# A change to a kernel

A Trainium2 kernel in Tile for eight cores. Each change is traced through the code before it is run; then its result is given, and at the end why.

## The inputs

From the reference program:

~~~python
kernel_name = 'mk_conv_preact_d2_conv_nchw512_9f81dd'
~~~

The reference program's inputs, by name, type and shape, before any split over the cores:

~~~text
x: bfloat16 [8, 512, 64, 64]
L0_conv_Wq: bfloat16 [512, 512]
L0_conv_bq: bfloat16 [512]
L0_conv_Wk: bfloat16 [512, 512]
L0_conv_bk: bfloat16 [512]
L0_conv_Wv: bfloat16 [512, 512]
L0_conv_bv: bfloat16 [512]
L1_conv_norm_g: bfloat16 [512]
L1_conv_norm_b: bfloat16 [512]
L1_conv_in_proj_w: bfloat16 [512, 128]
L1_conv_conv_w: bfloat16 [256, 4]
L1_conv_conv_b: bfloat16 [256]
L1_conv_x_proj_w: bfloat16 [40, 256]
L1_conv_dt_proj_w: bfloat16 [256, 8]
L1_conv_dt_proj_b: bfloat16 [256]
L1_conv_A_log: bfloat16 [256, 16]
L1_conv_D_param: bfloat16 [256]
L1_conv_out_proj_w: bfloat16 [128, 256]
L1_conv_proj_w: bfloat16 [512, 512]
L1_conv_proj_b: bfloat16 [512]
L1_conv_skip_scale: bfloat16 [1]
~~~

## The kernel

This version passes the check below. Parts that the changes do not touch are left out, as marked.

~~~python
from contextlib import ExitStack
import concourse.bass as bass
import concourse.tile as tile
from concourse import mybir
from concourse.libnrt import PhysicalAddress, get_dma_mask_from_physical
from concourse.replica_groups import logical_to_physical_core_id
F = mybir.ActivationFunctionType
ALU = mybir.AluOpType
AX = mybir.AxisListType
f32 = mybir.dt.float32
bf = mybir.dt.bfloat16
ET = mybir.EngineType
N_CORES = 8
C = 512
NC4 = 4
L = 4096
TM = 1024
NBLK = L // TM
STEPS = []
for _b in range(NBLK):
    for _c in range(NC4):
        if (_b, _c) in ((0, 0), (NBLK - 1, NC4 - 1)):
            STEPS += [(_b, _c, 0, 512), (_b, _c, 512, 512)]
        else:
            STEPS.append((_b, _c, 0, TM))
NK = len(STEPS)
FIN = [(b, 0, TM) for b in range(NBLK - 1)] + [(NBLK - 1, 0, 512), (NBLK - 1, 512, 512)]
NFIN = len(FIN)
DH = 2
S = 16
CS = [2, 4, 6, 12]
NCS = len(CS)
GROUPS = [list(range(N_CORES))]
def input_shard_spec():
    return {"x": (("core_a", "core_b", "hbm"), None, None, None)}
def kernel(tc: tile.TileContext, ins: dict, outs: list) -> None:
    nc = tc.nc
    out = outs[0]
    with ExitStack() as ctx:
        ctx.enter_context(nc.allow_low_precision(reason="bf16 operands, fp32 accumulation"))
        ctx.enter_context(nc.allow_non_contiguous_dma(reason="small parameter columns"))
        _body(nc, tc, ins, out, ctx)
def _body(nc, tc, ins, out, ctx):
    const = ctx.enter_context(tc.tile_pool(name="const", bufs=1))
    dram = ctx.enter_context(tc.tile_pool(name="dram", bufs=1, space=bass.MemoryType.DRAM))
    psm = ctx.enter_context(tc.tile_pool(name="psm", bufs=2, space=bass.MemoryType.PSUM))
    every = [
        dram.tile([N_CORES, 128, NC4 * FIN[b][2]], bf, name=f"every{b}", tag=f"every{b}") for b in range(NFIN)
    ]
    cc = ctx.enter_context(
        tc.collective(replica_groups=GROUPS, shared_outs=[e[:] for e in every], sems=NFIN + 1, alternate_barrier_sems=True)
    )
    ctx.enter_context(tc.manual_schedule())
    def P1(shape, dt, name):
        return const.tile(shape, dt, name=name, tag=name)
    def misc():
        return psm.tile([128, 512], f32, name="m", tag="m")
    pro = ctx.enter_context(ExitStack())
    prs = pro.enter_context(tc.tile_pool(name="pro", bufs=1))
    prp = pro.enter_context(tc.tile_pool(name="prp", bufs=1, space=bass.MemoryType.PSUM))
    def Q(shape, dt, name):
        return prs.tile(shape, dt, name=name, tag=name)
    x_sb = Q([128, NC4, L], bf, "x_sb")
    x0 = P1([128, NC4, 512], bf, "x0")
    xin = ins["x"].rearrange("o (c p) h w -> p (o c) (h w)", p=128)
    for c in range(NC4):
        nc.sync.dma_start(out=x_sb[:, c], in_=xin[:, c])
    pid = nc.sync.partition_id()
    wq = Q([128, 4, 512], bf, "wq")
    wk = Q([128, 4, 512], bf, "wk")
    wv = Q([128, 4, 512], bf, "wv")
    ipw = Q([128, 4, 128], bf, "ipw")
    for t_, k_ in ((wq, "L0_conv_Wq"), (wk, "L0_conv_Wk")):
        nc.sync.dma_start(out=t_[:], in_=ins[k_].rearrange("(n p) k -> p n k", p=128))
    bq_b = P1([128, 4], bf, "bq_b")
    nc.sync.dma_start(out=bq_b[:], in_=ins["L0_conv_bq"].rearrange("(n p) -> p n", p=128))
    nc.sync.dma_start(out=wv[:], in_=ins["L0_conv_Wv"].rearrange("(n p) k -> p n k", p=128))
    nc.sync.dma_start(out=ipw[:], in_=ins["L1_conv_in_proj_w"].rearrange("(n p) k -> p n k", p=128))
    xpw = Q([40, 256], bf, "xpw")
    nc.sync.dma_start(out=xpw[:], in_=ins["L1_conv_x_proj_w"][:, :])
    dpw = Q([128, 2, 8], bf, "dpw")
    nc.sync.dma_start(out=dpw[:], in_=ins["L1_conv_dt_proj_w"].rearrange("(n p) k -> p n k", p=128))
    opw = Q([128, 256], bf, "opw")
    nc.sync.dma_start(out=opw[:], in_=ins["L1_conv_out_proj_w"][:, :])
    ident = P1([128, 128], bf, "ident")
    nc.gpsimd.memset(ident[:], 0.0)
    nc.gpsimd.affine_select(
        out=ident[:], in_=ident[:], compare_op=ALU.not_equal, fill=1.0,
        base=0, pattern=[[-1, 128]], channel_multiplier=1,
    )
    grp = P1([128, 128], f32, "grp")
    nc.gpsimd.memset(grp[:], 1.0 / (16.0 * L))
    g3 = grp[:].rearrange("p (a b) -> p a b", b=16)
    nc.gpsimd.affine_select(
        out=g3, in_=g3, compare_op=ALU.is_ge, fill=0.0,
        base=0, pattern=[[-16, 8], [0, 16]], channel_multiplier=1,
    )
    nc.gpsimd.affine_select(
        out=g3, in_=g3, compare_op=ALU.is_ge, fill=0.0,
        base=15, pattern=[[16, 8], [0, 16]], channel_multiplier=-1,
    )
    ones_c = P1([128, 128], bf, "ones_c")
    nc.vector.memset(ones_c[:], 1.0 / C)
    dummy = P1([128, 1], f32, "dummy")
    nc.vector.memset(dummy[:], 1.0)
    ztile = Q([128, 1024], bf, "ztile")
    nc.gpsimd.memset(ztile[:], 0.0)
    def col(name, n, src):
        raw = P1([128, n], bf, name + "_r")
        nc.sync.dma_start(out=raw[:], in_=src.rearrange("(n p) -> p n", p=128))
        o = P1([128, n], f32, name)
        return o, raw
    cols = {}
    for nm, n, k_ in (
        ("bv16", 4, "L0_conv_bv"), ("norm_g", 4, "L1_conv_norm_g"), ("norm_b", 4, "L1_conv_norm_b"),
        ("conv_b", 2, "L1_conv_conv_b"), ("dt_b", 2, "L1_conv_dt_proj_b"), ("dparam", 2, "L1_conv_D_param"),
        ("proj_b", 4, "L1_conv_proj_b"),
    ):
        cols[nm] = col(nm, n, ins[k_])
    conv_wr = P1([128, 2, 4], bf, "conv_wr")
    nc.sync.dma_start(out=conv_wr[:], in_=ins["L1_conv_conv_w"].rearrange("(n p) k -> p n k", p=128))
    alog = P1([128, 2, S], bf, "alog")
    nc.sync.dma_start(out=alog[:], in_=ins["L1_conv_A_log"].rearrange("(n p) k -> p n k", p=128))
    skip_r = P1([128, 1], bf, "skip_r")
    nc.sync.dma_start(out=skip_r[:], in_=ins["L1_conv_skip_scale"].rearrange("(a b) -> a b", b=1).broadcast_to([128, 1]))
    nc.sync.dma_start(out=x0[:], in_=xin[:, :, 0:512])
    dgb = []
    for i in range(2):
        d = dram.tile([4, 128, 128 * S], bf, name=f"dgb{i}", tag=f"dgb{i}")
        for tt in range(4):
            nc.sync.dma_start(
                out=d[tt].rearrange("p (a f) -> p a f", a=2), in_=ztile[:].unsqueeze(1).broadcast_to([128, 2, 1024])
            )
        dgb.append(d)
    norm_g, norm_b, conv_b, dt_b, dparam, proj_b, bv16 = (
        cols[k_][0] for k_ in ("norm_g", "norm_b", "conv_b", "dt_b", "dparam", "proj_b", "bv16")
    )
    conv_w = P1([128, 2, 4], f32, "conv_w")
    skip_f = P1([128, 1], f32, "skip_f")
    A_neg = P1([128, 2, S], f32, "A_neg")
    skI = P1([128, 128], bf, "skI")
    dI = P1([128, 2, 128], bf, "dI")
    w_xi = P1([128, 4, 2, 128], bf, "w_xi")
    w_z = P1([128, 2, 128], bf, "w_z")
    w_xpA = P1([128, 2, 24], bf, "w_xpA")
    w_xpB = P1([128, 2, S + NCS], bf, "w_xpB")
    w_dt = P1([8, 256], bf, "w_dt")
    w_o = P1([128, 2, 128], bf, "w_o")
    w_p = P1([128, 4, 512], bf, "w_p")
    bias_o = P1([128, 4], f32, "bias_o")
    o_bf = P1([128, 4, 256], bf, "o_bf")
    r2 = P1([128, 4], f32, "r2")
    q2 = P1([128, 4], f32, "q2")
    nc.gpsimd.tensor_scalar(bv16[:], cols["bv16"][1][:], 16.0, None, ALU.mult)
    for nm in ("norm_g", "norm_b", "conv_b", "dt_b", "dparam", "proj_b"):
# ... lines 156 to 167 left out
    def wtp(dst, src, rows, eng):
        ps = prp.tile([128, 1024], bf, name="wt", tag="wt", bufs=2)
        w = src[0].shape[0]
        for i, s_ in enumerate(src):
            nc.tensor.transpose(ps[:rows, i * w : (i + 1) * w], s_, ident[:w, :w])
        p = ps[:rows, : len(src) * w]
        if eng == "a":
            nc.scalar.copy(dst, p)
        else:
            nc.vector.tensor_copy(dst, p)
# ... lines 178 to 180 left out
    xavp = [prp.tile([128, 2, 256], f32, name=f"xav{i}", tag=f"xav{i}", bufs=1) for i in range(2)]
    xsp = prp.tile([128, 2, 256], f32, name="xsp", tag="xsp", bufs=1)
    def xav_mm(c):
        v = x_sb[:, c].rearrange("p (a i w j) -> p a i w j", a=16, i=4, w=16)
        o = xavp[c // 2][:, c % 2].rearrange("p (a w) -> p a w", w=16)
        for i in range(4):
            for j in range(4):
                nc.tensor.matmul(o, ident[:], v[:, :, i, :, j], start=(i == 0 and j == 0), stop=(i == 3 and j == 3))
    def xs_mm(c):
        v = x_sb[:, c].rearrange("p (n k) -> p n k", k=16)
        for k in range(16):
            nc.tensor.matmul(xsp[:, c - 2], ident[:], v[:, :, k], start=(k == 0), stop=(k == 15))
    st3 = Q([128, 2], f32, "st3")
    HL = L // 2
# ... lines 195 to 212 left out
    def group_norm_coeffs(stats, r, q, nm):
        ps = misc()
        nc.tensor.matmul(ps[:, 0:8], grp[:], stats[:].rearrange("p c k -> p (c k)"), start=True, stop=True)
        mv = Q([128, 4, 2], f32, "mv" + nm)
        nc.vector.tensor_copy(mv[:].rearrange("p c k -> p (c k)"), ps[:, 0:8])
        va = Q([128, 4], f32, "va" + nm)
        nc.vector.tensor_tensor(va[:], mv[:, :, 0], mv[:, :, 0], ALU.mult)
        nc.vector.tensor_tensor(va[:], mv[:, :, 1], va[:], ALU.subtract)
        nc.vector.tensor_scalar(va[:], va[:], 0.0, 1e-5, ALU.max, ALU.add)
        nc.scalar.activation(r[:], va[:], F.Abs_reciprocal_sqrt)
        nc.vector.scalar_tensor_tensor(q[:], mv[:, :, 0], -1.0, r[:], ALU.mult, ALU.mult)
# ... lines 224 to 230 left out
    G = Q([128, 4, 512], bf, "G")
    for ci in range(4):
        ps = misc()
# ... lines 234 to 237 left out
    ps = misc()
# ... lines 239 to 246 left out
    RT = Q([128, 4, 256], bf, "RT")
    for ci in range(4):
        ps = misc()
# ... lines 250 to 257 left out
    V = Q([128, 2, 512], bf, "V")
    AT = Q([128, 2, 256], bf, "AT")
# ... lines 260 to 264 left out
        ps = misc()
# ... lines 266 to 280 left out
    for m in range(2):
        ps = prp.tile([128, 512], f32, name="wt", tag="wt", bufs=2)
# ... lines 283 to 297 left out
        ps = misc()
# ... lines 299 to 309 left out
    for h in range(2):
        ps = prp.tile([128, 1024], bf, name="wt", tag="wt", bufs=2)
# ... lines 312 to 321 left out
class _Act:
    FREE = (F.Identity, F.Copy, F.Square)
    def __init__(self, nc):
        self.nc, self.t, self.table = nc, 0.0, None
    def cost(self, out, func):
        n = 1
        for s_ in out.shape[1:]:
            n *= s_
        c = 0.19 + n * 0.00084
        if func not in self.FREE and func != self.table:
            c += 1.28
        return c
    def activation(self, out, in_, func, **kw):
        self.t += self.cost(out, func)
        if func not in self.FREE:
            self.table = func
        return self.nc.scalar.activation(out, in_, func, **kw)
    def copy(self, out, in_):
        self.t += self.cost(out, F.Copy)
        return self.nc.scalar.copy(out, in_)
def _main(nc, tc, ctx, out, g):
    sc = _Act(nc)
    x0, xin, ident, ones_c, dummy = g["x0"], g["xin"], g["ident"], g["ones_c"], g["dummy"]
    norm_g, norm_b, conv_b, dt_b = g["norm_g"], g["norm_b"], g["conv_b"], g["dt_b"]
    A_neg, skI, dI = g["A_neg"], g["skI"], g["dI"]
    w_xi, w_z, w_xpA, w_xpB, w_dt, w_o, w_p = (g[k] for k in ("w_xi", "w_z", "w_xpA", "w_xpB", "w_dt", "w_o", "w_p"))
    bias_o, o_bf, r2, q2, psm, const = (g[k] for k in ("bias_o", "o_bf", "r2", "q2", "psm", "const"))
    every, cc, pid, dgb = g["every"], g["cc"], g["pid"], g["dgb"]
    UN = DH * S
    NU = NK * UN
    DA_BUFS = 7
    Y_LAG = 4
    CB_AHEAD = 3
    work = ctx.enter_context(tc.tile_pool(name="work", bufs=2))
    psu = ctx.enter_context(tc.tile_pool(name="psu", bufs=2, space=bass.MemoryType.PSUM))
    psy = ctx.enter_context(tc.tile_pool(name="psy", bufs=1, space=bass.MemoryType.PSUM))
    drs = ctx.enter_context(tc.tile_pool(name="drs", bufs=2, space=bass.MemoryType.DRAM))
    def misc():
        return psm.tile([128, 512], f32, name="m", tag="m")
    def miscb():
        return psm.tile([128, 1024], bf, name="mb", tag="m")
    def W(shape, dt, tag, bufs=2):
        return work.tile(shape, dt, name=tag, tag=tag, bufs=bufs)
    negI = const.tile([128, 128], bf, name="negI", tag="negI")
    nc.gpsimd.tensor_scalar(negI[:], ident[:], -1.0, None, ALU.mult)
    hstate = const.tile([128, NC4 * UN], bf, name="hstate", tag="hstate")
    dga, dgc = [], []
    rs, bo, proj_b, ins = g["rs"], g["bo"], g["proj_b"], g["ins"]
    pbox = W([128, NC4 * TM], bf, "ym", 1)
    pw = pbox[:, 0:2048].rearrange("p (n k) -> p n k", k=512)
    g_row, b_row, jb = (pbox[:, 2048 + i * 512 : 2560 + i * 512] for i in range(3))
    xbox1 = W([128, NC4, TM], bf, "xr", 1)
    pg = xbox1[:, :, 512:1024]
    nc.sync.dma_start(out=pw, in_=ins["L1_conv_proj_w"].rearrange("(n p) k -> p n k", p=128))
    nc.sync.dma_start(out=g_row, in_=ins["L1_conv_norm_g"].rearrange("(a b) -> a b", a=1).broadcast_to([128, 512]))
    nc.sync.dma_start(out=b_row, in_=ins["L1_conv_norm_b"].rearrange("(a b) -> a b", a=1).broadcast_to([128, 512]))
    def fold_proj():
        for oi in range(4):
            nc.vector.scalar_tensor_tensor(pg[:, oi], pw[:, oi], 1.0, g_row, ALU.mult, ALU.mult, accum_out=rs[:, oi : oi + 1])
        for oi in range(4):
            nc.vector.scalar_tensor_tensor(jb, pw[:, oi], 1.0, b_row, ALU.mult, ALU.mult, accum_out=bo[:, oi : oi + 1])
        nc.vector.tensor_tensor(bias_o[:], bo[:], proj_b[:], ALU.add)
        nc.vector.tensor_scalar(rs[:], rs[:], 1.0 / C, None, ALU.mult)
        for oi in range(4):
            nc.vector.tensor_scalar(pg[:, oi], pg[:, oi], rs[:, oi : oi + 1], None, ALU.subtract)
    wps = {}
    def wp_p(j):
        ps = wps[j] = miscb()
        for i in range(4):
            nc.tensor.transpose(ps[:, i * 128 : (i + 1) * 128], pg[:, i, j * 128 : (j + 1) * 128], ident[:])
    def wp_a(j):
        sc.copy(w_p[:, j], wps.pop(j)[:, :512])
    zbox = W([128, 8, 64, NCS], bf, "dgC")
    ztile = zbox[:].rearrange("p t i s -> p (t i s)")[:, :TM]
    nc.gpsimd.memset(ztile, 0.0)
    for i in range(2):
        dga.append(g["dram"].tile([8, 128, 64 * S], bf, name=f"dga{i}", tag=f"dga{i}"))
        dgc.append(g["dram"].tile([8, 128, 64 * NCS], bf, name=f"dgc{i}", tag=f"dgc{i}"))
    def dga_zero(i, q):
        nc.sync.dma_start(
            out=dga[i][2 * q : 2 * q + 2].rearrange("t p f -> p t f"), in_=ztile.unsqueeze(1).broadcast_to([128, 2, TM])
        )
    def dgc_zero(i, q):
        nc.sync.dma_start(
            out=dgc[i][4 * q : 4 * q + 4].rearrange("t p f -> p t f"),
            in_=ztile[:, : 64 * NCS].unsqueeze(1).broadcast_to([128, 4, 64 * NCS]),
        )
    HS = [slice(j * 512, (j + 1) * 512) for j in range(2)]
    hooks = {}
    def at(n, f, *a):
        hooks.setdefault(n, []).append((f, a))
    def run_now(seq):
        for _, f, a in sorted(seq, key=lambda e: e[0]):
            f(*a)
    xn_t, st, ymt = {}, {}, {}
    soft = set()
    def stats_tasks(src, off, TL, need_mu, base, t_sq, add, first=False, b=None):
        nj = TL // 512
        b = {} if b is None else b
        HS = [slice(off + j * 512, off + (j + 1) * 512) for j in range(nj)]
        def sq(j):
            s = W([128, NC4, 512], bf, "t4", 1)
            if first:
                for c in range(NC4):
                    nc.vector.tensor_tensor(s[:, c], src()[:, c, HS[j]], src()[:, c, HS[j]], ALU.mult)
            else:
                sc.activation(s[:], src()[:, :, HS[j]], F.Square)
            b["sq"] = s
        def pm(j):
            p = misc()
            for c in range(NC4):
                nc.tensor.matmul(p[:], ones_c[:], src()[:, c, HS[j]], start=(c == 0), stop=(c == 3))
            b["pm"] = p
        def m2(j):
            if "va" not in b:
                b["va"] = W([128, TM], f32, "va", 1)
                b["rstd"] = W([128, TM], bf, "rstd", 1)
                if need_mu:
                    b["mu"] = W([128, TM], bf, "mu", 1)
            sc.activation(b["va"][:, HS[j]], b["pm"][:], F.Square)
            if need_mu:
                sc.copy(b["mu"][:, HS[j]], b["pm"][:])
        def pq(j):
            p = misc()
            for c in range(NC4):
                nc.tensor.matmul(p[:], ones_c[:], b["sq"][:, c], start=(c == 0), stop=(c == 3))
            b["pq"] = p
        def va(j):
            v = b["va"][:, HS[j]]
            nc.vector.scalar_tensor_tensor(v, b["pq"][:], 1e-5, v, ALU.add, ALU.subtract)
        def rsq():
            sc.activation(b["rstd"][:, off : off + TL], b["va"][:, off : off + TL], F.Abs_reciprocal_sqrt)
            if first == 2:
                sc.activation(dummy[:], dummy[:], F.Silu)
        for j in range(nj):
            t = base[j] if isinstance(base, tuple) else base + 2 * j
            add(t, sq, j)
            add(t, pm, j)
            add(t + 1, m2, j)
            add(t + 1, pq, j)
            add(t + (2 if first else 3), va, j)
        add(max(t_sq, t + (3 if first else 4)), rsq)
        return b
    def ln_in_tasks(blk, off, TL, box, t_h, t_st, t_sq, t_nm, add, first=0, add_rest=None, rest=None, spread=False):
        t0 = TM * blk + off
        nj = TL // 512
        xs = slice(off, off + TL)
        HS = [slice(off + j * 512, off + (j + 1) * 512) for j in range(nj)]
        def xload():
            if blk == 0:
                box["x", off] = xbox1
                nc.sync.dma_start(out=xbox1[:, :, 0:TL], in_=xin[:, :, t0 : t0 + TL])
                return
            box["x", off] = W([128, NC4, TL], bf, "xr", 1)
            nc.sync.dma_start(out=box["x", off][:], in_=xin[:, :, t0 : t0 + TL])
        if t0 == 0:
            box["x", off] = x0
        else:
            add(t_h - 4, xload)
        def hp(c, j):
            if "hb" not in box:
                box["hb"] = W([128, NC4, TM], bf, "hb", 1)
            ps = misc()
            a = t0 + j * 512
            nc.tensor.matmul(ps[:], ident[:], box["x", off][:, c, j * 512 : j * 512 + 512], start=True, stop=False)
            ob = o_bf[:, c, a // 16 : a // 16 + 32].unsqueeze(2).broadcast_to([128, 32, 16])
            nc.tensor.matmul(ps[:].rearrange("p (a b) -> p a b", b=16), ident[:], ob, start=False, stop=True)
            box[c, j] = ps
        def ha(c, j):
            sc.activation(box["hb"][:, c, HS[j]], box.pop((c, j))[:], F.Identity, bias=q2[:, c : c + 1], scale=r2[:, c : c + 1])
        for c in range(NC4):
            for j in range(nj):
                t = t_h + ((8, 14, 9, 15, 12, 16, 13, 17)[c * nj + j] if spread else c)
                add(t, hp, c, j)
            for j in range(nj):
                t = t_h + ((8, 14, 9, 15, 12, 16, 13, 17)[c * nj + j] if spread else c)
                add(t + 1, ha, c, j)
        b = stats_tasks(lambda: box["hb"], off, TL, True, t_st, t_sq, add, first, b=box)
        def norm(c):
            if off == 0:
# ... lines 502 to 506 left out
            d = box["hb"][:, c, xs]
            if spread and c == 0:
                nc.vector.tensor_tensor(b["mu"][:, xs], b["mu"][:, xs], b["rstd"][:, xs], ALU.mult)
            if not spread:
                nc.vector.tensor_tensor(d, d, b["mu"][:, xs], ALU.subtract)
            nc.vector.tensor_tensor(d, d, b["rstd"][:, xs], ALU.mult)
        def xnp(c, j):
            ps = box["n", c, j] = misc()
            nc.tensor.matmul(ps[:], ident[:], box["hb"][:, c, HS[j]], start=True, stop=False)
            nc.tensor.matmul(ps[:], negI[:], b["mu"][:, HS[j]], start=False, stop=True)
        def xnq(c, j):
            o = 3 + off + j * 512
            sc.activation(
                xn_t[blk, c][:, o : o + 512], box.pop(("n", c, j))[:], F.Identity,
                bias=norm_b[:, c : c + 1], scale=norm_g[:, c : c + 1],
            )
        def xna(c):
            sc.activation(
                xn_t[blk, c][:, 3 + off : 3 + off + TL], box["hb"][:, c, xs], F.Identity,
                bias=norm_b[:, c : c + 1], scale=norm_g[:, c : c + 1],
            )
        for c in range(NC4):
            ad, t = (add, t_nm) if c == 0 or add_rest is None else (add_rest, 0)
            dl = rest[c] if rest and c else (0, 10, 25, 33)[c] if spread else c
            ad(t + dl, norm, c)
            if spread:
                for j in range(nj):
                    ad(t + dl + 1 + j, xnp, c, j)
                    ad(t + dl + 2 + j, xnq, c, j)
            else:
                ad(t + dl + 1, xna, c)
    def stage_a_tasks(k, w, add):
        blk, c, off, TL = STEPS[k]
        cur = STEPS[k - 1][3] if k else 512
        nj = TL // 512
        wide = TL == 512
        NT = 4 if wide else 8
        dg = (dgb if wide else dga)[k % 2]
        d = {}
        st[k] = d
        ps_ = {}
        def alloc():
            d["xc"] = W([128, DH, TL], bf, "xc")
            d["zs"] = W([128, DH, TL], bf, "zs")
            d["dt"] = W([128, DH, TL], bf, "dt")
            d["dtxT"] = W([128, NT, 256], bf, "dtxT")
            d["diag"] = W([128, NT, 128 if wide else 64, S], bf, "diag")
            if not wide:
                d["dgC"] = W([128, NT, 64, NCS], bf, "dgC")
            d["cd"] = drs.tile([S, TL], bf, name="cd", tag="cd", bufs=2)
            d["xn"] = xn_t[blk, c]
        def s1p(h, j, z):
            ps = misc()
            xn = d["xn"]
            if z:
                nc.tensor.matmul(ps[:], w_z[:, h], xn[:, off + 3 + j * 512 : off + 515 + j * 512], start=True, stop=True)
            else:
                for tap in range(4):
                    nc.tensor.matmul(ps[:], w_xi[:, tap, h], xn[:, off + tap + j * 512 : off + tap + j * 512 + 512], start=(tap == 0), stop=(tap == 3))
            ps_[h, j, z] = ps
        def s1a(h, j, z):
            ps = ps_.pop((h, j, z))
            if z:
                sc.activation(d["zs"][:, h, HS[j]], ps[:], F.Silu)
            else:
                sc.activation(d["xc"][:, h, HS[j]], ps[:], F.Silu, bias=conv_b[:, h : h + 1])
        order = [(h, j, zz) for j in range(nj) for h in range(DH) for zz in range(2)]
        if k == 0:
            order = [(h, 0, zz) for zz in range(2) for h in range(DH)]
        no = len(order)
        add(w, alloc)
        add(w, s1p, *order[0])
        add(w, s1p, *order[1])
        nw = no // 2
        if k == 0:
            add(w + 1, s1a, *order[0])
            add(w + 1, s1a, *order[1])
            add(w + 1.6, s1p, *order[2])
            add(w + 1.7, s1p, *order[3])
            add(w + 1.8, s1a, *order[2])
            add(w + 2, s1a, *order[3])
        else:
            for i, o in enumerate(order):
                add(w + 1 + i // 2, s1a, *o)
                if i + 2 < no:
                    add(w + 1 + i // 2, s1p, *order[i + 2])
        def rp(j):
            if j == 0:
                d["rows"] = W([24, TL], bf, "rows", 1)
            ps = misc()
            for h in range(DH):
                nc.tensor.matmul(ps[:24], w_xpA[:, h], d["xc"][:, h, HS[j]], start=(h == 0), stop=(h == 1))
            ps_["r", j] = ps
        def ra(j):
            sc.copy(d["rows"][:, HS[j]], ps_.pop(("r", j))[:24])
        def cdd():
            nc.sync.dma_start(out=d["cd"][:], in_=d["rows"][8:24])
        def bp():
            ps = misc()
            SW = S if wide else S + NCS
            for tt in range(NT):
                for q in range(1 if wide else 2):
                    if wide:
                        sl, o = slice(tt * 128, tt * 128 + 128), ps[:, tt * SW : (tt + 1) * SW]
                    else:
                        sl, o = slice(q * 512 + tt * 64, q * 512 + tt * 64 + 64), ps[q * 64 : q * 64 + 64, tt * SW : (tt + 1) * SW]
                    for h in range(DH):
                        nc.tensor.matmul(o, d["xc"][:, h, sl], w_xpB[:, h, 0:SW], start=(h == 0), stop=(h == 1))
            ps_["b"] = ps
        def ba():
            SW = S if wide else S + NCS
            d["bT"] = W([128, NT, SW], bf, "bT", 1)
            sc.copy(d["bT"][:].rearrange("p t s -> p (t s)"), ps_.pop("b")[:, : NT * SW])
        def dgw():
            P = 128 if wide else 64
            for q in range(128 // P):
                v = dg[:, q * P : (q + 1) * P, 0:S]
                ap = [list(a) for a in v.ap]
                dst = bass.AP(v.tensor, v.offset, [[P * S + S, P], ap[0], [1, S]])
                nc.sync.dma_start(out=dst, in_=d["bT"][q * P : (q + 1) * P, :, 0:S])
                if not wide:
                    v = dgc[k % 2][:, q * P : (q + 1) * P, 0:NCS]
                    ap = [list(a) for a in v.ap]
                    dst = bass.AP(v.tensor, v.offset, [[P * NCS + NCS, P], ap[0], [1, NCS]])
                    nc.sync.dma_start(out=dst, in_=d["bT"][q * P : (q + 1) * P, :, S:])
        def dgcr():
            nc.sync.dma_start(
                out=d["dgC"][:].rearrange("p t i s -> p t (i s)"), in_=dgc[k % 2][:].rearrange("t p f -> p t f")
            )
        def dgr(tt):
            nc.sync.dma_start(out=d["diag"][:, tt], in_=dg[tt].rearrange("p (i s) -> p i s", s=S))
        def dgx(tt, eng):
            eng.tensor_tensor(
                d["diag"][:, tt], ident[:].unsqueeze(2).broadcast_to([128, 128, S]),
                d["bT"][:, tt].unsqueeze(1).broadcast_to([128, 128, S]), ALU.mult,
            )
        w2 = w + nw + 1
        if k == 0:
            w2 = w + 1.5
            add(w2, rp, 0)
            add(w2 + 0.15, ra, 0)
            add(w2 + 0.4, bp)
            add(w2 + 0.6, ba)
            add(w2 + 0.6, cdd)
            add(w2 + 0.6, dgw)
            add(w2 + 2.1, dgx, 2, nc.gpsimd)
            add(w2 + 2.1, dgx, 0, nc.vector)
            add(w2 + 2.2, dgr, 3)
        else:
            for j in range(nj):
                add(w2, rp, j)
                add(w2 + 1, ra, j)
            add(w2 + 1, bp)
            add(w2 + 2, ba)
            add(w2 + 2, cdd)
            add(w2 + 3, dgw)
            for tt in range(NT):
                add(w2 + 5 + tt, dgr, tt)
            if not wide:
                add(w2 + 9, dgcr)
        def dp(h, j):
            ps = misc()
            nc.tensor.matmul(ps[:], w_dt[:, h * 128 : (h + 1) * 128], d["rows"][0:8, HS[j]], start=True, stop=True)
            ps_["d", h, j] = ps
        def da(h, j):
            sc.activation(d["dt"][:, h, HS[j]], ps_.pop(("d", h, j))[:], F.Softplus, bias=dt_b[:, h : h + 1])
        w3 = w2 + (3 if cur == 512 else 5)
        if k == 0:
            add(w3 + 2, lambda: sc.activation(dummy[:], dummy[:], F.Exp))
            add(w3 + 5.1, dgx, 1, nc.vector)
        od = [(h, j) for h in range(DH) for j in range(nj)]
        add(w3, dp, *od[0])
        add(w3, dp, *od[1])
        for o in od[:2]:
            add(w3 + 1, da, *o)
        for o in od[2:]:
            add(w3 + 2, dp, *o)
        for o in od[2:]:
            add(w3 + 2, da, *o)
        pe_ = nc.gpsimd if cur == 1024 else nc.vector
        def dx():
            d["dtx"] = W([128, DH, TL], bf, "t4", 1)
            for h in range(DH):
                pe_.tensor_tensor(d["dtx"][:, h], d["dt"][:, h], d["xc"][:, h], ALU.mult)
        def a0c():
            d["dt0"] = W([128, DH], f32, "dt0", 2)
            nc.gpsimd.tensor_copy(d["dt0"][:], d["dt"][:, :, 0])
        def a0e():
            d["a0"] = W([128, DH, S], f32, "a0", 2)
            for h in range(DH):
                sc.activation(d["a0"][:, h], A_neg[:, h], F.Exp, scale=d["dt0"][:, h : h + 1])
        def a0m(h):
            d["c0", h] = W([128, S], bf, f"c0{h}", 2)
            nc.gpsimd.tensor_tensor(
                d["c0", h][:], d["a0"][:, h], hstate[:, c * UN + h * S : c * UN + (h + 1) * S], ALU.mult
            )
        if blk > 0 or off > 0:
            add(w3 + 3, a0c)
            add(w3 + 5, a0e)
            add(w3 + 6, a0m, 0)
            add(k * UN + 4 if off > 0 else w3 + 6, a0m, 1)
        def tpp(tg):
            ps = miscb()
            for i in range(4):
                tt = tg * 4 + i
                for h in range(DH):
                    o = slice(i * 256 + h * 128, i * 256 + h * 128 + 128)
                    if wide:
# ... lines 715 to 720 left out
        def tpa(tg):
            sc.copy(d["dtxT"][:, tg * 4 : tg * 4 + 4].rearrange("p t d -> p (t d)"), ps_.pop(("t", tg))[:])
# ... lines 723 to 729 left out
    def info(n):
        k, i = divmod(n, UN)
        h, s = divmod(i, S)
        return k, i, h, s, STEPS[k][3]
    def cont(k):
        return STEPS[k][0] > 0 or STEPS[k][2] > 0
    def exp_u(n):
        k, i, h, s, TL = info(n)
        t = W([128, TM], f32, "dA", DA_BUFS)
        sc.activation(t[:, :TL], st[k]["dt"][:, h], F.Exp, scale=A_neg[:, h, s : s + 1])
        dA[n] = t
    def cb_u(n):
        k, i, h, s, TL = info(n)
        t = W([128, TM], bf, "cb", 5)
        nc.sync.dma_start(out=t[:, :TL], in_=st[k]["cd"][s : s + 1, :].broadcast_to([128, TL]))
        cb[n] = t
    def mm_u(n):
        k, i, h, s, TL = info(n)
        d = st[k]
        t = psu.tile([128, TM], f32, name="u", tag="u")
        hs = slice(h * 128, (h + 1) * 128)
        if TL == 512:
            for tt in range(4):
                f0 = tt == 0 and cont(k)
                nc.tensor.matmul(t[:, tt * 128 : tt * 128 + 128], d["dtxT"][:, tt, hs], d["diag"][:, tt, :, s], start=True, stop=not f0)
                if f0:
                    nc.tensor.matmul(t[:, 0:1], ident[:], d["c0", h][:, s : s + 1], start=False, stop=True)
        else:
            for tt in range(8):
                for q in range(2):
                    r = slice(q * 64, q * 64 + 64)
                    o = q * 512 + tt * 64
                    f0 = o == 0 and cont(k)
                    nc.tensor.matmul(t[:, o : o + 64], d["dtxT"][r, tt, hs], d["diag"][r, tt, :, s], start=True, stop=not f0)
                    if f0:
                        nc.tensor.matmul(t[:, 0:1], ident[:], d["c0", h][:, s : s + 1], start=False, stop=True)
        u[n] = t
    def scan_u(n):
        k, i, h, s, TL = info(n)
        t = W([128, TM], bf, "hh", 5)
        nc.vector.tensor_tensor_scan(t[:, :TL], dA.pop(n)[:, :TL], u.pop(n)[:, :TL], 0.0, ALU.mult, ALU.add)
        hh[n] = t
    def is_c(n):
        k, i, h, s, TL = info(n)
        skip = {0: (12, 18, 20, 22, 28), 1: (12, 22, 28), 2: (4, 12, 20, 22, 28), 3: (12, 22, 28)}[STEPS[k][1]]
        return TL == 1024 and s in CS and i not in skip
    def tp_c(n):
        ps = miscb()
        for tt in range(8):
            for q in range(2):
                sl = hh[n][:, q * 512 + tt * 64 : q * 512 + tt * 64 + 64]
                nc.tensor.transpose(ps[q * 64 : q * 64 + 64, tt * 128 : tt * 128 + 128], sl, ident[:])
        cps[n] = ps
    def cp_c(n):
        t = W([128, 8, 128], bf, "hT", 2)
        sc.copy(t[:].rearrange("p t d -> p (t d)"), cps.pop(n)[:])
        z[n] = t
    def z_u(n):
        k, i, h, s, TL = info(n)
        blk, c, off, _ = STEPS[k]
        if not is_c(n):
            t = W([128, TM], bf, "z", 6)
            e = nc.vector if n in (NU - 6, NU - 4, NU - 2, NU - 1) else nc.gpsimd
            e.tensor_tensor(t[:, :TL], hh[n][:, :TL], cb.pop(n)[:, :TL], ALU.mult)
            z[n] = t
        if blk * TM + off + TL < L:
            idx = c * UN + i
            nc.sync.dma_start(out=hstate[:, idx : idx + 1], in_=hh[n][:, TL - 1 : TL])
    def y_u(n):
        k, i, h, s, TL = info(n)
        if s == 0:
            ybox[0] = psy.tile([128, TM], f32, name="y", tag="y")
        y = ybox[0]
        zz = z.pop(n)
# ... lines 804 to 814 left out
    def ycopy(k, h):
        TL = STEPS[k][3]
        if h == 0:
            st[k]["yg"] = W([128, DH, TL], bf, "yg", 1)
        sc.copy(st[k]["yg"][:, h], ybox[0][:, :TL])
    def gate(k, h):
        v = st[k]["yg"][:, h]
        e = nc.gpsimd if STEPS[k][3] == TM and (h == 0 or STEPS[k + 1][3] == TM) else nc.vector
        e.tensor_tensor(v, v, st[k]["zs"][:, h], ALU.mult)
    def op_p(k, j):
        blk, c, off, _ = STEPS[k]
        d = st[k]
        ps = misc()
        for h in range(DH):
            nc.tensor.matmul(ps[:], w_o[:, h], d["yg"][:, h, HS[j]], start=(h == 0), stop=False)
        nc.tensor.matmul(ps[:], skI[:], d["xn"][:, off + 3 + j * 512 : off + 515 + j * 512], start=False, stop=True)
        d["op", j] = ps
    def op_a(k, j):
        blk, c, off, _ = STEPS[k]
        if blk not in ymt:
            ymt[blk] = W([128, NC4, TM], bf, "ym", 1)
        sc.copy(ymt[blk][:, c, off + j * 512 : off + j * 512 + 512], st[k].pop(("op", j))[:])
    def final_x(box, blk):
        box["x"] = W([128, NC4, TM], bf, "xr", 1)
        nc.sync.dma_start(out=box["x"][:], in_=xin[:, :, blk * TM : (blk + 1) * TM])
    def final_tasks(fi, xbox, t_st, t_sq, t_nm, t_pr, t_send, t_out, add, pieces, sp=1):
        blk, off, TL = FIN[fi]
        t0 = blk * TM + off
        nj = TL // 512
        box = {}
        xs = slice(off, off + TL)
        HX = [slice(off + j * 512, off + (j + 1) * 512) for j in range(nj)]
        last = fi == NFIN - 1
        b = {} if last else stats_tasks(lambda: ymt[blk], off, TL, False, t_st, t_sq, add, False)
        def norm(c):
            v = ymt[blk][:, c, xs]
            nc.vector.tensor_tensor(v, v, b["rstd"][:, xs], ALU.mult)
# ... lines 852 to 869 left out
        def pa(o, j):
            sc.activation(box["osb"][:, o, HS[j]], box.pop((o, j))[:], F.Identity, bias=bias_o[:, o : o + 1])
        if last:
# ... lines 873 to 880 left out
            def xop(o):
                ps = box[o] = misc()
                a = t0
                nc.tensor.matmul(ps[:], ident[:], xbox["x"][:, o, xs], start=True, stop=False)
                ob = o_bf[:, o, a // 16 : a // 16 + 32].unsqueeze(2).broadcast_to([128, 32, 16])
                nc.tensor.matmul(ps[:].rearrange("p (a b) -> p a b", b=16), ident[:], ob, start=False, stop=True)
            def xoa(o):
                sc.activation(xo[:, o], box.pop(o)[:], F.Identity, bias=bias_o[:, o : o + 1])
            def sq3():
                sc.activation(sq[:, 0:3], ym[:, 0:3, xs], F.Square)
            def st3():
                for nm, v in (("m", lambda c: ym[:, c, xs]), ("q", lambda c: sq[:, c])):
                    p = stp[nm] = misc()
                    for c in range(3):
                        nc.tensor.matmul(p[:], ones_c[:], v(c), start=(c == 0), stop=False)
            def pj3(o):
                if o % 2 == 0:
                    pj["t"] = psu.tile([128, TM], f32, name="u", tag="u")
                pj[o] = pj["t"][:, (o % 2) * 512 : (o % 2) * 512 + 512]
                for c in range(3):
                    nc.tensor.matmul(pj[o], w_p[:, c, o * 128 : (o + 1) * 128], ym[:, c, xs], start=(c == 0), stop=False)
            def pj4(o):
                nc.tensor.matmul(pj[o], w_p[:, 3, o * 128 : (o + 1) * 128], ym[:, 3, xs], start=False, stop=True)
            def rest():
# ... lines 905 to 907 left out
                op = psy.tile([128, TM], f32, name="y", tag="y")[:, :TL]
# ... lines 909 to 946 left out
        od = out.rearrange("r (c p) h w -> r c p (h w)", p=128)
        def send(pi, c0, c1, parts=1, last=True):
            osb = box["osb"]
            recv = cc.sems[fi + pi]
# ... lines 951 to 966 left out
        def put(rc):
            with tc.If(pid == 0):
                for r, c0, c1 in rc:
                    nc.sync.dma_start(
                        out=od[r, c0:c1, :, t0 : t0 + TL].rearrange("c p t -> p c t"),
                        in_=every[fi][r][:, c0 * TL : c1 * TL].rearrange("p (c t) -> p c t", t=TL),
                    )
        if pieces == 1:
            if TL == TM:
                for i, t in enumerate(t_send):
                    add(t, send, 0, i, i + 1, NC4, i == NC4 - 1)
            else:
# ... lines 979 to 982 left out
            else:
                for i in range(0, 32, 2):
                    j = i // 2
                    add(t_out + (2 * j if j < 6 else UN - 21 + 2 * j), put, allp[i : i + 2])
        else:
            h = NC4 // pieces
            for p in range(pieces):
                box["send", p] = lambda p=p: send(p, p * h, (p + 1) * h)
                box["put", p] = lambda p=p: put([(r, p * h, (p + 1) * h) for r in range(N_CORES)])
        return box
    dA, cb, u, hh, z, cps, ybox = {}, {}, {}, {}, {}, {}, [None]
    pre = []
    def eadd(n, f, *a):
        pre.append((n, f, a))
    box0 = {}
    ln_in_tasks(0, 0, 512, box0, 0, 5, 9, 11, eadd, 2, at, (0, 18, 34, 64))
    stage_a_tasks(0, 20, eadd)
    eadd(20.9, fold_proj)
    def pe_warm():
        ps = misc()
        for _ in range(8):
            nc.tensor.matmul(ps[:], ident[:], x0[:, 0], start=True, stop=True)
    eadd(8, pe_warm)
    for j in range(4):
        at(2 * UN + 1 + 2 * j, wp_p, j)
        at(2 * UN + 2 + 2 * j, wp_a, j)
    ln_in_tasks(0, 512, 512, box0, 0, 5, 8, 9, lambda n, f, *a: (at if n >= 0 else eadd)(n, f, *a), 1, at, (0, 20, 37, 67))
    run_now(pre)
    for i in range(2):
        for q in range(4):
            at(i * 24 + 8 + q * 3, dga_zero, i, q)
        for q in range(2):
            at(i * 24 + 20 + q * 3, dgc_zero, i, q)
    noexp = set()
    SIL = 12
    for k in range(NK):
        blk, c, off, TL = STEPS[k]
        o = k * UN
        if k > 0:
            nj = STEPS[k - 1][3] // 512
            q = 2 if nj == 1 else 0
            at(o + 6 - q // 2, gate, k - 1, 1)
            for j in range(nj):
                at(o + 8 - q, op_p, k - 1, j)
                at(o + 9 - q, op_a, k - 1, j)
        at(o + (21 if TL == TM else 24), gate, k, 0)
        if c == 0 and blk > 0:
            final_tasks(blk - 1, {}, o + 10, o + 17, o + 18, o + 17, (o + 28, o + 33, o + 37, o + 41), o + UN + 10, at, 1, (2, 8, 10, 13, 15, 17, 19, 21))
        if k == NK - 1:
            xlast = {}
            final_tasks(NFIN - 2, xlast, o + 8, o + 12, o + 13, o + 13, o + 22, o + 29, at, 1, 2)
            flast = []
            at(o + 21, lambda: flast.append(final_tasks(NFIN - 1, xlast, o + 22, 0, 0, 0, 0, 0, at, 2)))
        if c == 1 and blk + 1 < NBLK:
            ln_in_tasks(blk + 1, 0, TM, {}, o + 18, (o + UN + 1, o + UN + 5), o + UN + 23, o + UN + 25, at, spread=True)
        if k + 1 < NK:
            noexp.update(stage_a_tasks(k + 1, o + SIL, at))
    for n in range(CB_AHEAD):
        cb_u(n)
# ... lines 1042 to 1046 left out
    sc.t = 0.0
    for n in range(NU + Y_LAG + 2):
        TL = info(min(n, NU - 1))[4]
        dur = 2.25 if TL == 1024 else 1.18
        slot_end = max(slot_end, fin.get(n, 0.0)) + dur
        sc.t = max(sc.t, slot_end - dur)
# ... lines 1053 to 1092 left out
~~~

## The check

Each version is built for the chip and then run in the instruction-level simulator with its race detector on. The run must end, and the outputs must be finite and agree with the reference within bounds. A version can fail by a data race, a semaphore race, a deadlock, NaN or inf, wrong values, a read of memory that it has not written, or a refusal by the build. The simulator fills memory that was never written with NaN and refuses most reads of bytes that still belong to an earlier tile. Tile gives a tile its slot at its first write; tiles of one tag take their slots in the order in which the code first writes them, while other ready work may be reordered; a deadlock over slots is found when the kernel is built.

## Change 1, to the kernel above

~~~diff
--- before.py
+++ after.py
@@ -19,7 +19,7 @@
 STEPS = []
 for _b in range(NBLK):
     for _c in range(NC4):
-        if (_b, _c) in ((0, 0), (NBLK - 1, NC4 - 1)):
+        if (_b, _c) == (NBLK - 1, NC4 - 1):
             STEPS += [(_b, _c, 0, 512), (_b, _c, 512, 512)]
         else:
             STEPS.append((_b, _c, 0, TM))
@@ -61,7 +61,8 @@
     def Q(shape, dt, name):
         return prs.tile(shape, dt, name=name, tag=name)
     x_sb = Q([128, NC4, L], bf, "x_sb")
-    x0 = P1([128, NC4, 512], bf, "x0")
+    pg = P1([128, 4, 512], bf, "pg")
+    half = P1([128, 64], bf, "half")
     xin = ins["x"].rearrange("o (c p) h w -> p (o c) (h w)", p=128)
     for c in range(NC4):
         nc.sync.dma_start(out=x_sb[:, c], in_=xin[:, c])
@@ -72,7 +73,7 @@
     ipw = Q([128, 4, 128], bf, "ipw")
     for t_, k_ in ((wq, "L0_conv_Wq"), (wk, "L0_conv_Wk")):
         nc.sync.dma_start(out=t_[:], in_=ins[k_].rearrange("(n p) k -> p n k", p=128))
-    bq_b = P1([128, 4], bf, "bq_b")
+    bq_b = Q([128, 4], bf, "bq_b")
     nc.sync.dma_start(out=bq_b[:], in_=ins["L0_conv_bq"].rearrange("(n p) -> p n", p=128))
     nc.sync.dma_start(out=wv[:], in_=ins["L0_conv_Wv"].rearrange("(n p) k -> p n k", p=128))
     nc.sync.dma_start(out=ipw[:], in_=ins["L1_conv_in_proj_w"].rearrange("(n p) k -> p n k", p=128))
@@ -88,6 +89,7 @@
         out=ident[:], in_=ident[:], compare_op=ALU.not_equal, fill=1.0,
         base=0, pattern=[[-1, 128]], channel_multiplier=1,
     )
+    nc.gpsimd.tensor_tensor(half[:], ident[:, 0:64], ident[:, 64:128], ALU.add)
     grp = P1([128, 128], f32, "grp")
     nc.gpsimd.memset(grp[:], 1.0 / (16.0 * L))
     g3 = grp[:].rearrange("p (a b) -> p a b", b=16)
@@ -106,7 +108,7 @@
     ztile = Q([128, 1024], bf, "ztile")
     nc.gpsimd.memset(ztile[:], 0.0)
     def col(name, n, src):
-        raw = P1([128, n], bf, name + "_r")
+        raw = Q([128, n], bf, name + "_r")
         nc.sync.dma_start(out=raw[:], in_=src.rearrange("(n p) -> p n", p=128))
         o = P1([128, n], f32, name)
         return o, raw
@@ -117,13 +119,12 @@
         ("proj_b", 4, "L1_conv_proj_b"),
     ):
         cols[nm] = col(nm, n, ins[k_])
-    conv_wr = P1([128, 2, 4], bf, "conv_wr")
+    conv_wr = Q([128, 2, 4], bf, "conv_wr")
     nc.sync.dma_start(out=conv_wr[:], in_=ins["L1_conv_conv_w"].rearrange("(n p) k -> p n k", p=128))
-    alog = P1([128, 2, S], bf, "alog")
+    alog = Q([128, 2, S], bf, "alog")
     nc.sync.dma_start(out=alog[:], in_=ins["L1_conv_A_log"].rearrange("(n p) k -> p n k", p=128))
-    skip_r = P1([128, 1], bf, "skip_r")
+    skip_r = Q([128, 1], bf, "skip_r")
     nc.sync.dma_start(out=skip_r[:], in_=ins["L1_conv_skip_scale"].rearrange("(a b) -> a b", b=1).broadcast_to([128, 1]))
-    nc.sync.dma_start(out=x0[:], in_=xin[:, :, 0:512])
     dgb = []
     for i in range(2):
         d = dram.tile([4, 128, 128 * S], bf, name=f"dgb{i}", tag=f"dgb{i}")
@@ -341,7 +342,7 @@
         return self.nc.scalar.copy(out, in_)
 def _main(nc, tc, ctx, out, g):
     sc = _Act(nc)
-    x0, xin, ident, ones_c, dummy = g["x0"], g["xin"], g["ident"], g["ones_c"], g["dummy"]
+    pg, half, xin, ident, ones_c, dummy = g["pg"], g["half"], g["xin"], g["ident"], g["ones_c"], g["dummy"]
     norm_g, norm_b, conv_b, dt_b = g["norm_g"], g["norm_b"], g["conv_b"], g["dt_b"]
     A_neg, skI, dI = g["A_neg"], g["skI"], g["dI"]
     w_xi, w_z, w_xpA, w_xpB, w_dt, w_o, w_p = (g[k] for k in ("w_xi", "w_z", "w_xpA", "w_xpB", "w_dt", "w_o", "w_p"))
@@ -371,7 +372,7 @@
     pw = pbox[:, 0:2048].rearrange("p (n k) -> p n k", k=512)
     g_row, b_row, jb = (pbox[:, 2048 + i * 512 : 2560 + i * 512] for i in range(3))
     xbox1 = W([128, NC4, TM], bf, "xr", 1)
-    pg = xbox1[:, :, 512:1024]
+    nc.sync.dma_start(out=xbox1[:], in_=xin[:, :, 0:TM])
     nc.sync.dma_start(out=pw, in_=ins["L1_conv_proj_w"].rearrange("(n p) k -> p n k", p=128))
     nc.sync.dma_start(out=g_row, in_=ins["L1_conv_norm_g"].rearrange("(a b) -> a b", a=1).broadcast_to([128, 512]))
     nc.sync.dma_start(out=b_row, in_=ins["L1_conv_norm_b"].rearrange("(a b) -> a b", a=1).broadcast_to([128, 512]))
@@ -413,6 +414,8 @@
     def run_now(seq):
         for _, f, a in sorted(seq, key=lambda e: e[0]):
             f(*a)
+    noexp = set()
+    SIL = 12
     xn_t, st, ymt = {}, {}, {}
     soft = set()
     def stats_tasks(src, off, TL, need_mu, base, t_sq, add, first=False, b=None):
@@ -468,14 +471,10 @@
         xs = slice(off, off + TL)
         HS = [slice(off + j * 512, off + (j + 1) * 512) for j in range(nj)]
         def xload():
-            if blk == 0:
-                box["x", off] = xbox1
-                nc.sync.dma_start(out=xbox1[:, :, 0:TL], in_=xin[:, :, t0 : t0 + TL])
-                return
             box["x", off] = W([128, NC4, TL], bf, "xr", 1)
             nc.sync.dma_start(out=box["x", off][:], in_=xin[:, :, t0 : t0 + TL])
         if t0 == 0:
-            box["x", off] = x0
+            box["x", off] = xbox1
         else:
             add(t_h - 4, xload)
         def hp(c, j):
@@ -489,7 +488,10 @@
             box[c, j] = ps
         def ha(c, j):
             sc.activation(box["hb"][:, c, HS[j]], box.pop((c, j))[:], F.Identity, bias=q2[:, c : c + 1], scale=r2[:, c : c + 1])
-        for c in range(NC4):
+        for c, j in [(c, j) for j in range(nj) for c in range(NC4)] if blk == 0 else []:
+            add(t_h + j * NC4 + c, hp, c, j)
+            add(t_h + j * NC4 + c + 1, ha, c, j)
+        for c in range(NC4 if blk else 0):
             for j in range(nj):
                 t = t_h + ((8, 14, 9, 15, 12, 16, 13, 17)[c * nj + j] if spread else c)
                 add(t, hp, c, j)
@@ -537,7 +539,7 @@
                 ad(t + dl + 1, xna, c)
     def stage_a_tasks(k, w, add):
         blk, c, off, TL = STEPS[k]
-        cur = STEPS[k - 1][3] if k else 512
+        cur = STEPS[k - 1][3] if k else TM
         nj = TL // 512
         wide = TL == 512
         NT = 4 if wide else 8
@@ -551,7 +553,7 @@
             d["dt"] = W([128, DH, TL], bf, "dt")
             d["dtxT"] = W([128, NT, 256], bf, "dtxT")
             d["diag"] = W([128, NT, 128 if wide else 64, S], bf, "diag")
-            if not wide:
+            if not wide and k > 0:
                 d["dgC"] = W([128, NT, 64, NCS], bf, "dgC")
             d["cd"] = drs.tile([S, TL], bf, name="cd", tag="cd", bufs=2)
             d["xn"] = xn_t[blk, c]
@@ -572,19 +574,27 @@
                 sc.activation(d["xc"][:, h, HS[j]], ps[:], F.Silu, bias=conv_b[:, h : h + 1])
         order = [(h, j, zz) for j in range(nj) for h in range(DH) for zz in range(2)]
         if k == 0:
-            order = [(h, 0, zz) for zz in range(2) for h in range(DH)]
+            order = [(h, j, 0) for j in range(nj) for h in range(DH)]
+            zord = [(h, j, 1) for h in range(DH) for j in range(nj)]
+            at(SIL + 5, s1p, *zord[0])
+            at(SIL + 5, s1p, *zord[1])
+            for o in zord[:2]:
+                at(SIL + 5, s1a, *o)
+            at(SIL + 5, s1p, *zord[2])
+            at(SIL + 5, s1p, *zord[3])
+            for o in zord[2:]:
+                at(SIL + 5, s1a, *o)
+            noexp.add(SIL + 5)
         no = len(order)
         add(w, alloc)
         add(w, s1p, *order[0])
         add(w, s1p, *order[1])
         nw = no // 2
         if k == 0:
-            add(w + 1, s1a, *order[0])
-            add(w + 1, s1a, *order[1])
-            add(w + 1.6, s1p, *order[2])
-            add(w + 1.7, s1p, *order[3])
-            add(w + 1.8, s1a, *order[2])
-            add(w + 2, s1a, *order[3])
+            for i, o in enumerate(order):
+                add(w + 1, s1a, *o)
+                if i + 2 < no:
+                    add(w + 1, s1p, *order[i + 2])
         else:
             for i, o in enumerate(order):
                 add(w + 1 + i // 2, s1a, *o)
@@ -637,21 +647,22 @@
             nc.sync.dma_start(out=d["diag"][:, tt], in_=dg[tt].rearrange("p (i s) -> p i s", s=S))
         def dgx(tt, eng):
             eng.tensor_tensor(
-                d["diag"][:, tt], ident[:].unsqueeze(2).broadcast_to([128, 128, S]),
-                d["bT"][:, tt].unsqueeze(1).broadcast_to([128, 128, S]), ALU.mult,
+                d["diag"][:, tt], half[:].unsqueeze(2).broadcast_to([128, 64, S]),
+                d["bT"][:, tt, 0:S].unsqueeze(1).broadcast_to([128, 64, S]), ALU.mult,
             )
         w2 = w + nw + 1
         if k == 0:
             w2 = w + 1.5
-            add(w2, rp, 0)
-            add(w2 + 0.15, ra, 0)
-            add(w2 + 0.4, bp)
-            add(w2 + 0.6, ba)
-            add(w2 + 0.6, cdd)
-            add(w2 + 0.6, dgw)
-            add(w2 + 2.1, dgx, 2, nc.gpsimd)
-            add(w2 + 2.1, dgx, 0, nc.vector)
-            add(w2 + 2.2, dgr, 3)
+            for j in range(nj):
+                add(w2, rp, j)
+                add(w2 + 0.2, ra, j)
+            add(w2 + 0.3, bp)
+            add(w2 + 0.4, ba)
+            add(w2 + 0.5, cdd)
+            for tt in (5, 6, 7):
+                add(w2 + 0.6, dgx, tt, nc.gpsimd)
+            for tt in (0, 1):
+                add(w2 + 0.6, dgx, tt, nc.vector)
         else:
             for j in range(nj):
                 add(w2, rp, j)
@@ -670,10 +681,11 @@
             ps_["d", h, j] = ps
         def da(h, j):
             sc.activation(d["dt"][:, h, HS[j]], ps_.pop(("d", h, j))[:], F.Softplus, bias=dt_b[:, h : h + 1])
-        w3 = w2 + (3 if cur == 512 else 5)
+        w3 = w2 + (0.7 if k == 0 else 3 if cur == 512 else 5)
         if k == 0:
-            add(w3 + 2, lambda: sc.activation(dummy[:], dummy[:], F.Exp))
-            add(w3 + 5.1, dgx, 1, nc.vector)
+            add(w3 + 3, lambda: sc.activation(dummy[:], dummy[:], F.Exp))
+            for tt in (2, 3, 4):
+                add(w3 + 5.1, dgx, tt, nc.vector)
         od = [(h, j) for h in range(DH) for j in range(nj)]
         add(w3, dp, *od[0])
         add(w3, dp, *od[1])
@@ -683,7 +695,7 @@
             add(w3 + 2, dp, *o)
         for o in od[2:]:
             add(w3 + 2, da, *o)
-        pe_ = nc.gpsimd if cur == 1024 else nc.vector
+        pe_ = nc.gpsimd if cur == 1024 and k > 0 else nc.vector
         def dx():
             d["dtx"] = W([128, DH, TL], bf, "t4", 1)
             for h in range(DH):
@@ -772,7 +784,7 @@
     def is_c(n):
         k, i, h, s, TL = info(n)
         skip = {0: (12, 18, 20, 22, 28), 1: (12, 22, 28), 2: (4, 12, 20, 22, 28), 3: (12, 22, 28)}[STEPS[k][1]]
-        return TL == 1024 and s in CS and i not in skip
+        return k > 0 and TL == 1024 and s in CS and i not in skip
     def tp_c(n):
         ps = miscb()
         for tt in range(8):
@@ -995,26 +1007,23 @@
     def eadd(n, f, *a):
         pre.append((n, f, a))
     box0 = {}
-    ln_in_tasks(0, 0, 512, box0, 0, 5, 9, 11, eadd, 2, at, (0, 18, 34, 64))
+    ln_in_tasks(0, 0, TM, box0, 0, (5, 9), 13, 14, eadd, 2, at, (0, 3, 22, 38))
     stage_a_tasks(0, 20, eadd)
     eadd(20.9, fold_proj)
+    for j in range(4):
+        at(UN + 1 + 2 * j, wp_p, j)
+        at(UN + 2 + 2 * j, wp_a, j)
     def pe_warm():
         ps = misc()
         for _ in range(8):
-            nc.tensor.matmul(ps[:], ident[:], x0[:, 0], start=True, stop=True)
-    eadd(8, pe_warm)
-    for j in range(4):
-        at(2 * UN + 1 + 2 * j, wp_p, j)
-        at(2 * UN + 2 + 2 * j, wp_a, j)
-    ln_in_tasks(0, 512, 512, box0, 0, 5, 8, 9, lambda n, f, *a: (at if n >= 0 else eadd)(n, f, *a), 1, at, (0, 20, 37, 67))
+            nc.tensor.matmul(ps[:], ident[:], xbox1[:, 0, 0:512], start=True, stop=True)
+    eadd(13.5, pe_warm)
     run_now(pre)
     for i in range(2):
         for q in range(4):
-            at(i * 24 + 8 + q * 3, dga_zero, i, q)
+            at(i * 24 + 1 + q * 2, dga_zero, 1 - i, q)
         for q in range(2):
-            at(i * 24 + 20 + q * 3, dgc_zero, i, q)
-    noexp = set()
-    SIL = 12
+            at(i * 24 + 9 + q * 2, dgc_zero, 1 - i, q)
     for k in range(NK):
         blk, c, off, TL = STEPS[k]
         o = k * UN
~~~

### Trace

**1. Hunks in order.**
- `STEPS`: pair (0,0) becomes one step of 1024, so NK goes from 18 to 17 and every later k drops by one. This changes the parity of `dga[k % 2]`, `dgc[k % 2]` and `dgb[k % 2]`.
- `x0` leaves const; `pg` [128,4,512] bf and `half` [128,64] bf enter it. `half` is a gpsimd sum of two column halves of `ident`.
- `bq_b`, the raw columns, `conv_wr`, `alog` and `skip_r` move from const to the prologue pool.
- `_main`: `pg` and `half` come from `g`; `xbox1` is loaded whole at the start.
- `noexp` and `SIL` are defined earlier.
- `ln_in_tasks`: `xload` loses its blk 0 branch, and `hp`/`ha` get an order for blk 0.
- `stage_a_tasks`: k = 0 is now narrow (NT = 8). No `dgC`, z projections hooked at 17, `dgx` on 64 columns, new times, `dx` on vector.
- `is_c` is false for k = 0.
- Calls: one `ln_in_tasks` over TM, `wp_p` at UN+1, `pe_warm` on `xbox1`, zeroing order `1 - i`.

**2. Names and space.** `pg` takes 4·512·2 = 4096 bytes per partition, exactly what `x0` took. `half` adds 128 bytes, and raw columns leave const. Pool tags touched by k = 0 already hold 1024-wide tiles, so their slots do not grow. How `g` is built is in a left-out line; `g["rs"]` and `g["bo"]` come the same way, and the printed lines show no reader of `x0` left.

**3. Raw columns in the prologue pool.** Is any read after that pool closes? `_main` takes `norm_g`, `norm_b`, `conv_b`, `dt_b`, `proj_b`, which are element 0 of `col`, still made by `P1`. `A_neg`, `skI` and `conv_w` are also `P1`. No raw name occurs in the printed `_main`.

**4. `half` and `dgx`.** `ident[:, 0:64] + ident[:, 64:128]` is 1 at (p, p mod 64) and 0 elsewhere, exact in bf16, with both operands in SBUF and the same partitions. It follows the `affine_select` that finishes `ident`, a tracked dependence.
`bp` with `wide` false puts token q·512+tt·64+i at partition q·64+i, columns tt·20 to tt·20+19. The total is 160 fp32 columns, inside one 2 KiB bank. `dgx` takes `d["bT"][:, tt, 0:S]` as [128,64,16] against `half`, so `diag[q*64+i, tt, i, s]` holds B of that token, and other i are written as zero.
`mm_u` multiplies `d["dtxT"][r, tt, hs]` by `d["diag"][r, tt, :, s]` into columns q·512+tt·64 on: the same mapping. Coverage is tt 5, 6, 7 on gpsimd, 0, 1 and 2, 3, 4 on vector: all eight, so nothing in `diag` stays unwritten.

**5. Layer norm of block 0, in time order.** Times for `hp` are j·4+c = 0..7, and `ha` comes one later. At t = 5 the stable sort gives `ha(0,1)`, `hp(1,1)`, `sq(0)`, `pm(0)`. At 6: `ha(1,1)`, `hp(2,1)`, `m2(0)`, `pq(0)`.
Can two "m" slots lock up? `pm(0)` needs the slot of `hp(0,1)`, released by `ha(0,1)` just before. `hp(2,1)` needs `hp(1,1)`, released by `ha(1,1)`. `pq(0)` needs the slot of `pm(0)`, read by `m2(0)` before it. `hp(3,1)` at 7 follows `ha(2,1)`. No cycle.
`sq(1)` at 9 follows the last `ha` (3,1) at 8. `va(1)` is at 11, `rsq` at max(13, 12) = 13, `norm(0)` at 14, `xna(0)` at 15. `rsq` covers all 1024 columns, and `m2` wrote both halves of `va` and `mu`.

**6. `xbox1`.** It is written whole by `nc.sync.dma_start(out=xbox1[:], in_=xin[:, :, 0:TM])`. `pg` no longer shares its columns 512:1024, so `fold_proj` at 20.9 cannot overwrite x. `pe_warm` at 13.5 reads columns 0:512, after the load. The next "xr" tile is block 1's, at n = 32+18−4 = 46, long after the reads end.

**7. Channels 1 to 3.** `rest` gives `norm` at n = 3, 22, 38 and `xna` at 4, 23, 39. Their consumers `s1p` for k = 1, 2, 3 start at 12, 44, 76. Do the slots of `xn_t` suffice? Its allocation is left out. Channel 0 is read by `op_p(0, j)` at 40, so four tiles live together around 38. The unchanged steady state writes a new c = 3 at offset 26 of step 3 while the old c = 3 is read 14 slots later, together with new c = 0, 1, 2: a heavier demand. `hb`, `mu` and `rstd` are last read by 39; block 1 takes `hb` at 58 and `va` at 66.

**8. `stage_a` for k = 0, w = 20.** `alloc`, then `s1p` (0,0), (1,0); at 21 `s1a`, `s1p` alternate through (0,1), (1,1), two slots at most pending. `rp` 21.5, `ra` 21.7, `bp` 21.8, `ba` 21.9, `cdd` 22.0, `dgx` 22.1. `bp` reads both halves of `xc`, complete at 21. w3 = 22.2: `dp` twice, `da` at 23.2, the rest at 24.2, dummy Exp at 25.2 after the last Softplus. The times of `dx` and `tpp` are in left-out lines; other 1024 steps also finish `da` at w3+2, so a `dx` placed for them comes later.

**9. z projections at n = 17.** Is `zs` ready for `gate`? All four halves are written at 17; `gate(0,0)` is at 21 and `gate(0,1)` at 38. Step 1's own `s1a` end at 16 and its `rp` at 17 registers after these hooks, so the order is two `s1p`, two `s1a`, two `s1p`, two `s1a`, then `rp`. `noexp` gains 17; the loop that uses it is left out, and the set steers where Exp work is placed.

**10. Scratch zeroing.** k = 1 uses index 1: `dga_zero(1, q)` at 1, 3, 5, 7 and `dgc_zero(1, q)` at 9, 11. Its `dgw` is at w2+3 = 12+5+3 = 20. k = 2 uses index 0: zeros at 25..31 and 33, 35; `dgw` at 52. k = 0 issues neither `dgw` nor `dgr`, so an unzeroed read cannot arise there.
`zbox` holds one of two "dgC" slots until 35. k = 1 takes the other at 26, k = 2 needs the first at 58. The wide steps are k = 15 and 16, on `dgb[1]` and `dgb[0]`, both zeroed in the prologue.

**11. `is_c`, `wp`, state.** With `is_c` false, `z_u` pops `cb` for all 32 units of k = 0 and never needs `dgC`; the first three `cb_u` run unconditionally. `cont(0)` is false, so no `c0` is read. `wp_p`/`wp_a` run at 33..40, registered before `op_p` at 40, so `wp_a(3)` frees its tile first. `ymt[0]` takes the "ym" slot at 41, after `fold_proj` finished with `pbox`. `w_p` is first used by block 0's projection, at step 4.

**12. Weighing.** No printed line yields an unwritten read, a wrong mapping or a slot cycle. The riskiest new access is the 64-column `diag` of step 0, closed by `half[:].unsqueeze(2).broadcast_to([128, 64, S])` matching `r = slice(q * 64, q * 64 + 64)`. Remaining doubt lies in the left-out times of `dx`/`tpp` and the use of `noexp`. The forecast is a pass.

Verdict before the run: it passes the check (chance of passing: 82 in 100).

### Result

The version passed the check.

## Why change 1 passed

A near version deadlocked:

~~~text
concourse.bass_interp.DeadlockException: Deadlock detected!
Tile m_1486 (needed by I-1487, InstMatmult from kernel.py::564) is waiting for a slot of tag 'm' (without tag= or offset=, a tile's tag is its name) of pool 'psm' (bufs=2); all of that tag's slots are held by m_1454, m_1457.
If the tiles on a line above must be live at the same time, raise bufs= for their tag or give some of them another tag.
Core 0, ins I-1489, InstMatmult from kernel.py::564 deadlocked waiting for instruction I-1487, InstMatmult from kernel.py::564 to start in instruction I-1489
[cut]
~~~

From that version to this one:

~~~diff
--- before.py
+++ after.py
@@ -581,9 +581,9 @@
             for o in zord[:2]:
                 at(SIL + 5, s1a, *o)
-            at(SIL + 6, s1p, *zord[2])
-            at(SIL + 6, s1p, *zord[3])
+            at(SIL + 5, s1p, *zord[2])
+            at(SIL + 5, s1p, *zord[3])
             for o in zord[2:]:
-                at(SIL + 6, s1a, *o)
-            noexp.update((SIL + 5, SIL + 6))
+                at(SIL + 5, s1a, *o)
+            noexp.add(SIL + 5)
         no = len(order)
         add(w, alloc)
~~~

The place most easily broken is `psm`, tag "m", with two slots. Step 1's `rp(0)` and `rp(1)` run at hook 17 (12+4+1), take both slots, and their readers `ra` come only at 18. The z projections of step 0 were registered earlier, by `stage_a_tasks(0, 20, eadd)`, so within a hook they should come first.

In this version all four z matmuls and their `s1a` stand at `SIL + 5` = 17, before `rp`: two `s1p`, two `s1a`, two `s1p`, two `s1a`. Each pair is read before the next needs a slot, and both slots are free when `rp` starts.

The near version put the second pair at 18. There `s1p(zord[2])` stands before `ra(0)`, so it needs a slot that only `ra` frees, while on ScalarE `ra` stands behind the `s1a` that reads this very `s1p`: a cycle. The message fits: m_1486 waits for a slot held by m_1454 and m_1457. Their numbering, three apart for a tile and two matmuls, fits `rp`; I-1487 and I-1489 stand on line 564, which by the hunk headers is the `w_z` matmul of `s1p`; two of these in a row occur only in `zord`, since step 1's own order alternates them with the four-tap matmuls.

The two slots come from `psm`'s `bufs=2`, which the message repeats; that tiles of one tag get them in code order is stated under the check.

On a chip. No chip run of this version is shown, and a pass in the simulator leaves that open.

The trace in hindsight. The forecast was right. Step 9 decided it: it lists the z order at 17 and notes that step 1's `rp` "registers after these hooks", which is what keeps the two slots free. It does not say that `rp` then holds both slots until 18, so the reason is only half reached, and step 12 named the 64-column `diag` as riskiest instead. Steps 7, 8 and 9 rest partly on left-out lines: the `xn_t` allocation, the times of `dx` and `tpp`, the loop that uses `noexp`. The pass settles those doubts for the checker.

To carry over. When matmuls that take a two-slot PSUM tag are moved to another hook, list who holds both slots at that point and whether their readers stand later in code order, behind the moved work's own readers on the same engine.
